# A change to a kernel

A Trainium2 kernel in raw Bass. Each change is traced through the code before it is run; then its result is given, and at the end why.

## The inputs

The reference program's inputs, by name, type and shape:

~~~text
r_dense_t: float32 [2048, 256]
ids: int32 [2048, 26]
tbl_0: float32 [125000, 64]
tbl_1: float32 [125000, 64]
tbl_2: float32 [12500, 64]
tbl_3: float32 [125000, 64]
tbl_4: float32 [1250, 64]
tbl_5: float32 [1000, 64]
tbl_6: float32 [12500, 64]
tbl_7: float32 [1250, 64]
tbl_8: float32 [1000, 64]
tbl_9: float32 [1000, 64]
tbl_10: float32 [1000, 64]
tbl_11: float32 [1000, 64]
tbl_12: float32 [1250, 64]
tbl_13: float32 [1250, 64]
tbl_14: float32 [1000, 64]
tbl_15: float32 [1250, 64]
tbl_16: float32 [12500, 64]
tbl_17: float32 [12500, 64]
tbl_18: float32 [12500, 64]
tbl_19: float32 [1000, 64]
tbl_20: float32 [12500, 64]
tbl_21: float32 [1000, 64]
tbl_22: float32 [1000, 64]
tbl_23: float32 [12500, 64]
tbl_24: float32 [1000, 64]
tbl_25: float32 [12500, 64]
W_top1: float32 [768, 512]
b_top1: float32 [512]
W_top2: float32 [512, 256]
b_top2: float32 [256]
W_top3: float32 [256, 1]
L0_rec_Wd: float32 [128, 256]
L0_rec_gd: float32 [128]
L0_rec_bd: float32 [128]
L0_rec_Ws: float32 [128, 64]
L0_rec_gs: float32 [128]
L0_rec_bs: float32 [128]
L0_rec_Wsi: float32 [32, 26]
L0_rec_gsi: float32 [32]
L0_rec_bsi: float32 [32]
L0_rec_Wl: float32 [512, 528]
L0_rec_gl: float32 [512]
L0_rec_bl: float32 [512]
~~~

## The kernel

This version passes the check below. Parts that the changes do not touch are left out, as marked.

~~~python
import concourse.bass as bass
import numpy as np
from concourse import mybir
from contextlib import ExitStack
BATCH = 2048
NF = 26
DSP = 64
E = 128
PROJ = 32
DD = 256
MAXD = 512
USED = 384
H1, H2 = 512, 256
EPS = 1e-5
P = 128
TILE = 128
TILES = BATCH // TILE
GROUP = 4
CHUNK = 4 * GROUP
CHUNKS = TILE // CHUNK
ROWS = GROUP * NF
ZK = 6
BLOCKS = [(q, PROJ - 1 - q) for q in range(0, PROJ - ZK + 1, ZK)]
REST_AT = sum(n for _, n in BLOCKS)
REST_Q = ZK * len(BLOCKS)
COLS = REST_Q + ZK
X_AT, ONE_AT = PROJ, PROJ + 1
SUM_STEP, ONE_STEP = ONE_AT - REST_Q, ONE_AT - REST_Q + 1
WCUT = 64
assert REST_AT + PROJ == P - 1 and REST_Q == PROJ - 2 and REST_AT >= WCUT and ONE_STEP < ZK
UK = USED // P
DK = DD // P
PIECES = [(0, 4), (4, 7), (7, 10), (10, 13)]
SLOTS = TILE // 4
MOVES = len(BLOCKS) + 2
_FIELDS = [("ident", P), ("ident_sum", P), ("delta_p", ZK * PROJ), ("delta_q", ZK * PROJ), ("bsi_p", ZK),
# ... lines 37 to 39 left out
FIELD = {}
NPAR = 0
# ... lines 42 to 44 left out
def build(nc, tables, ids, params, bs_row, dense_t, wl, w1, w2, out):
    fp32 = mybir.dt.float32
    i32 = mybir.dt.int32
    f32r = mybir.dt.float32r
    ALU = mybir.AluOpType
    ACT = mybir.ActivationFunctionType
    AX = mybir.AxisListType
    with ExitStack() as ctx:
        def sb(name, shape, dt=fp32):
            return ctx.enter_context(nc.sbuf_tensor(name, shape, dt))
        def bank(name):
            return ctx.enter_context(nc.psum_tensor(name, [P, 512], fp32))
        def sem(name):
            return ctx.enter_context(nc.semaphore(name))
# ... lines 59 to 62 left out
        dense_sb = sb("dense_sb", [P, DK, BATCH])
        wl_hi = sb("wl_hi", [P, ZK, MAXD], f32r)
        wl_lo = sb("wl_lo", [P, ZK, MAXD], f32r)
# ... lines 66 to 71 left out
        eps_sb = sb("eps_sb", [P, 1])
# ... lines 73 to 75 left out
        x_rs = sb("x_rs", [P, TILES])
        x_t = sb("x_t", [P, BATCH])
        x_sum = sb("x_sum", [P, TILES, ZK])
        sum_dram = nc.dram_tensor("sum_dram", (TILES, TILE, ZK), fp32).ap()
        idx = [sb(f"idx{i}", [P, NF], i32) for i in range(2)]
        emb = [sb(f"emb{i}", [P, NF, DSP]) for i in range(2)]
        emb_t = [sb(f"emb_t{i}", [P, TILE, NF]) for i in range(2)]
        feat = [sb(f"feat{i}", [P, TILE, COLS]) for i in range(2)]
        sq_y = [sb(f"sq_y{i}", [P, 512]) for i in range(2)]
        ss_y = [sb(f"ss_y{i}", [P, 4]) for i in range(2)]
        sd_y = [sb(f"sd_y{i}", [P, 4]) for i in range(2)]
        rs_y = [sb(f"rs_y{i}", [P, 4]) for i in range(2)]
        y_sb = [sb(f"y_sb{i}", [P, 4, E]) for i in range(2)]
# ... lines 89 to 94 left out
        z_hi = sb("z_hi", [P, ZK, TILE], f32r)
        z_lo = sb("z_lo", [P, ZK, TILE], f32r)
        z_dram = [nc.dram_tensor(f"z_dram{i}", (4, PROJ, COLS // ZK, SLOTS * ZK), fp32).ap() for i in range(2)]
        zn = sb("zn", [P, USED])
        l_stats = sb("l_stats", [P, 6])
        l_mv = sb("l_mv", [P, 2])
        l_sd = sb("l_sd", [P, 1])
        l_rs = sb("l_rs", [P, 1])
        zn_t = sb("zn_t", [P, UK, TILE])
        h1_t = sb("h1_t", [P, H1 // P, TILE])
        h2_t = sb("h2_t", [P, H2 // P, TILE])
        out_sb = sb("out_sb", [1, BATCH])
        pair_sum, pair_q = (zn_t[:, :, :].rearrange("p a b -> p (a b)")[:, i * ZK * PROJ:(i + 1) * ZK * PROJ]
                            .rearrange("p (k r) -> p k r", k=ZK) for i in range(2))
        xn = feat[0][:, :, :].rearrange("p a b -> p (a b)")[:, 0:BATCH].rearrange("p (t e) -> p t e", t=TILES)
        p_y = [bank(f"p_y{i}") for i in range(2)]
        p_u = [bank(f"p_u{i}") for i in range(2)]
        p_z = [bank(f"p_z{i}") for i in range(2)]
        p_t = bank("p_t")
        p_o = bank("p_o")
        def F(name, lo=0, hi=P):
            a, b = FIELD[name]
            return par[lo:hi, a:b]
        s_par = sem("s_par")
        s_dense = sem("s_dense")
        s_wl = sem("s_wl")
        s_w12 = sem("s_w12")
        s_bsrow = sem("s_bsrow")
        s_idx = [sem(f"s_idx{i}") for i in range(2)]
        s_gather = [sem(f"s_gather{i}") for i in range(2)]
        s_start = sem("s_start")
        s_clear = sem("s_clear")
        s_xmm = sem("s_xmm")
# ... lines 128 to 148 left out
        s_ssy = sem("s_ssy")
        s_sdy = sem("s_sdy")
        s_rsy = sem("s_rsy")
        s_ysb = sem("s_ysb")
        s_u = sem("s_u")
# ... lines 154 to 159 left out
        s_zs = sem("s_zs")
        s_tr = sem("s_tr")
        s_embt = sem("s_embt")
# ... lines 163 to 165 left out
        s_zlo = sem("s_zlo")
        s_l = sem("s_l")
        s_lst = sem("s_lst")
        s_lmv = sem("s_lmv")
        s_lsd = sem("s_lsd")
        s_lrs = sem("s_lrs")
        s_zn = sem("s_zn")
        s_zt = sem("s_zt")
        s_znt = sem("s_znt")
# ... lines 175 to 179 left out
        s_osb = sem("s_osb")
        s_out = sem("s_out")
        block = ctx.enter_context(nc.Block())
        def need(eng, s, value):
            if not isinstance(value, int) or value > 0:
                eng.wait_ge(s, value)
        def over_tiles(eng, tile):
            for t in (0, 1):
                tile(t, t, 0)
            with eng.Fori(1, TILES // 2 - 1) as i:
                for par_ in range(2):
                    tile(i * 2 + par_, None, i, par_)
            for t in range(TILES - 2, TILES + 2):
                tile(t, t, t // 2)
        COMBINE, NORM, INTERACT = 1, 2, 4
        def piece_chunk(known):
            return 4 if known == 0 else 3
        def there(known, c, lag=0):
            return known is None or 0 <= known * CHUNKS + c - lag < TILES * CHUNKS
        @block.sync
        def _(sp):
            sp.dma_start(idx[0][:, :], ids[0:TILE, :]).then_inc(s_idx[0], 16)
            sp.dma_start(par[:, :], params).then_inc(s_par, 16)
            sp.dma_start(idx[1][:, :], ids[TILE:2 * TILE, :]).then_inc(s_idx[1], 16)
            sp.dma_start(dense_sb[:, :, :], dense_t.rearrange("(k p) b -> p k b", p=P)).then_inc(s_dense, 16)
            sp.dma_start(wl_sb[:, :, :], wl).then_inc(s_wl, 16)
            for b in range(2):
                sp.dma_start(y_sb[b][ROWS:ROWS + 1, :, :], bs_row).then_inc(s_bsrow, 16)
            sp.dma_start(w1_sb[:, 0:UK, :],
                         w1[0:USED, :].rearrange("(k p) n -> p k n", p=P)).then_inc(s_w12, 16)
            sp.dma_start(w1_sb[:, UK:UK + DK, :],
                         w1[MAXD:MAXD + DD, :].rearrange("(k p) n -> p k n", p=P)).then_inc(s_w12, 16)
            sp.dma_start(w2_sb[:, :, :], w2.rearrange("(k p) n -> p k n", p=P)).then_inc(s_w12, 16)
            sp.wait_ge(s_xs, 1)
            sp.dma_start(sum_dram.rearrange("t b k -> b t k"), x_sum[:, :, :]).then_inc(s_sumd, 16)
            sp.wait_ge(s_sumd, 16)
            sums = sum_dram.rearrange("t b k -> t (b k)")
            def held(value):
                return value if isinstance(value, int) else sp.snap(value)
            def tile(t, known, uses, b=None):
                b = known % 2 if b is None else b
                if known is None or known + 2 < TILES:
                    row, gathered = held((t + 2) * TILE), held((uses + 1) * (16 * NF))
                    sp.wait_ge(s_gather[b], gathered)
                    sp.dma_start(idx[b][:, :], ids[bass.ds(row, TILE), :]).then_inc(s_idx[b], 16)
                if known is None or 1 <= known <= TILES:
                    o = 1 - b
                    staged, row = held(t * CHUNKS), held(t - 1)
                    need(sp, s_zs, staged)
                    sp.dma_start(z_dram[o].rearrange("g p j n -> (g p) (j n)"),
                                 z_stage[o][:, :, :, :].rearrange("p j i q -> p (j i q)")).then_inc(s_zd, 16)
                    sp.wait_ge(s_zd, t * 16)
                    src = z_dram[o].rearrange("g p j n -> p j g n")
                    dst = z_k[o][:, :, :, :].rearrange("p g i q -> p g (i q)")
                    at = 0
                    for j, (q, n) in enumerate(BLOCKS):
                        sp.dma_start(dst[at:at + n, :, :], src[q + 1:q + 1 + n, j, :, :]).then_inc(s_zk[o], 16)
                        at += n
                    sp.dma_start(dst[at:at + PROJ, :, :], src[:, len(BLOCKS), :, :]).then_inc(s_zk[o], 16)
                    sp.dma_start(dst[P - 1:P, :, :].rearrange("p g n -> p (g n)"),
                                 sums[bass.ds(row, 1), :]).then_inc(s_zk[o], 16)
            over_tiles(sp, tile)
            sp.wait_ge(s_osb, TILES)
            sp.dma_start(out.rearrange("b a -> a b"), out_sb[:, :]).then_inc(s_out, 16)
            sp.wait_ge(s_out, 16)
        @block.gpsimd
        def _(pool):
            def tile(t, known, uses, b=None):
                if known is not None and known >= TILES:
                    return
                b = known % 2 if b is None else b
                pool.wait_ge(s_idx[b], (uses + 1) * 16)
                need(pool, s_tr, (t - 1) * len(PIECES))
                pool.sem_inc(s_start, 1)
                for n in range(NF):
                    pool.indirect_dma_start(
                        emb[b][:, n, :], None, tables[n],
                        bass.IndirectOffsetOnAxis(ap=idx[b][:, n:n + 1], axis=0)).then_inc(s_gather[b], 16)
            over_tiles(pool, tile)
        @block.tensor
        def _(pe):
            banks = [p_y[0], p_y[1], p_u[0], p_u[1]]
            pe.wait_ge(s_par, 16)
            pe.wait_ge(s_dense, 16)
# ... lines 264 to 271 left out
            pe.wait_ge(s_cen, 2)
            pe.matmul(p_o[:, 0:P], F("ident_sum", 0, ROWS), wsi_c[0:ROWS, :], start=True, stop=True).then_inc(s_wsimm, 1)
            pe.wait_ge(s_wl, 16)
            pe.wait_ge(s_fold, 7)
# ... lines 276 to 282 left out
            for q in range(4):
                for i in range(4):
                    last = pe.transpose(xbanks[q][:, i * TILE:i * TILE + TILE], xn[:, 4 * q + i, :], F("ident"))
                last.then_inc(s_xtr, 1)
            def transposes(t, b, k, uses):
                if k == 0:
                    pe.wait_ge(s_gather[b], (uses + 1) * (16 * NF))
                need(pe, s_embt, (t * len(PIECES) + k) * 2)
                a, z = PIECES[k]
                for n in range(a, z):
                    last = pe.transpose(p_t[:, (n - a) * TILE:(n - a + 1) * TILE],
                                        emb[b][:, 2 * n:2 * n + 2, :].rearrange("p n d -> p (n d)"), F("ident"))
                last.then_inc(s_tr, 1)
            for k in range(len(PIECES)):
                transposes(0, 0, k, 0)
            pe.wait_ge(s_bsrow, 32)
            def project(s, c, b):
                for g in range(4):
                    e0 = g * SLOTS + c * GROUP
                    last = pe.matmul(p_y[c % 2][0:ROWS, g * E:g * E + E],
                                     emb_t[b][:, e0:e0 + GROUP, :].rearrange("p a b -> p (a b)"),
                                     ws_c[:, :], start=True, stop=True)
                last.then_inc(s_y, 1)
            def combine(c):
                for g in range(4):
                    last = pe.matmul(p_u[c % 2][:, g * P:g * P + P], y_sb[c % 2][0:ROWS + 1, g, :],
                                     wsi_c[0:ROWS + 1, :], start=True, stop=True)
                last.then_inc(s_u, 1)
            def interact(c, b):
                for e in range(CHUNK):
                    i, g = e // 4, e % 4
                    v = feat[b][:, g * SLOTS + c * GROUP + i, :]
                    last = pe.matmul(p_z[c % 2][32 * g:32 * g + 32, i * COLS:(i + 1) * COLS],
                                     v[:, 0:PROJ], v, start=True, stop=True)
                last.then_inc(s_z, 1)
            def layer(lhs, rhs, first=False, final=False):
                for k in range(ZK):
                    last = pe.matmul(p_o[:, :], lhs[:, k, :], rhs[:, k, :],
                                     start=first and k == 0, stop=final and k == ZK - 1)
                if final:
                    last.then_inc(s_l, 1)
            def tile(t, known, uses, b=None):
                live = known is None or known < TILES
# ... lines 326 to 330 left out
                for c in range(CHUNKS):
# ... lines 332 to 337 left out
                    if there(known, c, INTERACT):
                        if known == 0 and c == INTERACT:
                            pe.wait_ge(s_wadd, 2)
                        need(pe, s_feat, s - 3)
                        need(pe, s_zs, s - 5)
                        interact((c - INTERACT) % CHUNKS, b if c >= INTERACT else o)
                    if c == 3 and known == 0:
                        pe.wait_ge(s_clear, 1)
                        pe.wait_ge(s_wsi, 1)
                        pe.wait_ge(s_xt, 4)
                        for n in range(TILES):
                            last = pe.matmul(p_o[:, n:n + 1], x_t[:, n * TILE:(n + 1) * TILE], ones[:, :],
                                             start=True, stop=True)
                        last.then_inc(s_xsmm, 1)
                    if c in (3, 4) and prev2:
                        if c == 3:
                            pe.wait_ge(s_w12, 48)
                            pe.wait_ge(s_znt, (t - 1) * UK)
                        for m in range(2 * (c - 3), 2 * (c - 2)):
                            for k in range(UK + DK):
                                rhs = zn_t[:, k, :] if k < UK else dense_sb[:, k - UK, bass.ds((t - 2) * TILE, TILE)]
                                last = pe.matmul(p_o[:, m * TILE:(m + 1) * TILE], w1_sb[:, k, m * P:(m + 1) * P],
                                                 rhs, start=(k == 0), stop=(k == UK + DK - 1))
                        if c == 4:
                            last.then_inc(s_h1, 1)
                    if c == 5 and prev2:
                        pe.wait_ge(s_h1t, (t - 1) * (H1 // P))
                        for m in range(H2 // P):
                            for k in range(H1 // P):
                                last = pe.matmul(p_o[:, m * TILE:(m + 1) * TILE], w2_sb[:, k, m * P:(m + 1) * P],
                                                 h1_t[:, k, :], start=(k == 0), stop=(k == H1 // P - 1))
                        last.then_inc(s_h2, 1)
                    if c == 6 and prev:
                        pe.wait_ge(s_zhi, t)
                        pe.wait_ge(s_wlo, ZK)
                        need(pe, s_h2t, t - 1)
                        layer(z_hi, wl_hi, first=True)
                        layer(z_hi, wl_lo)
                    if c == 7 and prev:
                        pe.wait_ge(s_zlo, t)
                        layer(z_lo, wl_hi, final=True)
                    k = c - piece_chunk(known)
                    if 0 <= k < len(PIECES) and nxt:
                        nuses = (known + 1) // 2 if known is not None else uses + b
                        transposes(t + 1, o, k, nuses)
                    if c == 7 and prev2:
                        pe.wait_ge(s_h2t, t - 1)
                        pe.wait_ge(s_embt, min(t + 2, TILES) * 2 * len(PIECES) if known is not None
                                   else (t + 2) * (2 * len(PIECES)))
                        for k in range(H2 // P):
# ... lines 388 to 390 left out
                    if there(known, c, COMBINE):
                        need(pe, s_ysb, s)
                        need(pe, s_feat, s - 2)
                        combine((c - COMBINE) % CHUNKS)
                    if c == 1 and prev2:
                        pe.wait_ge(s_zn, t - 1)
                        need(pe, s_osb, t - 2)
                        for k in range(UK):
                            last = pe.transpose(p_t[:, k * TILE:(k + 1) * TILE], zn[:, k * P:(k + 1) * P], F("ident"))
                        last.then_inc(s_zt, 1)
            over_tiles(pe, tile)
        @block.scalar
        def _(act):
            act.wait_ge(s_clear, 1)
            act.wait_ge(s_xmv, TILES)
            act.activation(x_sd[:, :], x_mv[:, :, 1], ACT.Sqrt, bias=eps_sb[:, 0:1]).then_inc(s_xsd, 1)
            xbanks = [p_y[0], p_y[1], p_u[0], p_u[1]]
            for q in range(4):
                act.wait_ge(s_xtr, q + 1)
                act.activation(x_t[:, 512 * q:512 * q + 512], xbanks[q][:, :], ACT.Identity,
                               scale=F("gd"), bias=F("bd")).then_inc(s_xt, 1)
            def land(t, k, b):
                need(act, s_tr, t * len(PIECES) + k + 1)
                a, z = PIECES[k]
                src = p_t[:, 0:(z - a) * TILE].rearrange("p (n b) -> p n b", n=z - a)
                for h in range(2):
                    dst = emb_t[b][64 * h:64 * h + 64, :, 2 * a + h:2 * z:2].rearrange("p b n -> p n b")
                    act.activation(dst, src[64 * h:64 * h + 64, :, :], ACT.Copy).then_inc(s_embt, 1)
            act.wait_ge(s_clear, 3)
            for k in range(len(PIECES)):
                land(0, k, 0)
            def tile(t, known, uses, b=None):
# ... lines 423 to 428 left out
                for c in range(CHUNKS):
# ... lines 430 to 435 left out
                    if live:
                        need(act, s_y, s + 1)
                        need(act, s_rsy, s - 1)
                        for g in range(4):
                            last = act.activation(sq_y[q][0:ROWS, g * E:g * E + E], p_y[q][0:ROWS, g * E:g * E + E],
                                                  ACT.Square, accum_out=ss_y[q][0:ROWS, g:g + 1])
                        last.then_inc(s_ssy, 1)
                    if there(known, c, NORM):
                        need(act, s_ssu, s - 1)
                        need(act, s_rsu, s - 3)
                        act.activation(sd_u[q][:, :], ss_u[q][:, :], ACT.Sqrt, scale=1.0 / PROJ,
                                       bias=eps_sb[:, 0:1]).then_inc(s_sdu, 1)
                    if live:
                        need(act, s_ssy, s + 1)
                        act.activation(sd_y[q][0:ROWS, :], ss_y[q][0:ROWS, :], ACT.Sqrt, scale=1.0 / E,
                                       bias=eps_sb[0:ROWS, 0:1]).then_inc(s_sdy, 1)
                    if there(known, c, INTERACT):
                        zb = b if c >= INTERACT else o
                        zc = (c - INTERACT) % CHUNKS
                        need(act, s_z, s - 3)
                        if zc == 0:
                            need(act, s_zk[zb], uses * (16 * MOVES))
                        act.activation(
                            z_stage[zb][:, :, zc * GROUP:(zc + 1) * GROUP, :].rearrange("p j i q -> p i j q"),
                            p_z[q][:, 0:GROUP * COLS].rearrange("p (i j q) -> p i j q", i=GROUP, q=ZK),
                            ACT.Copy).then_inc(s_zs, 1)
                    if c == 3 and known == 0:
                        act.wait_ge(s_xsmm, 1)
                        act.activation(x_sum[:, :, SUM_STEP], p_o[:, 0:TILES], ACT.Copy).then_inc(s_xs, 1)
                    if known == 0 and c < ZK:
                        act.wait_ge(s_wls, ZK)
                        act.wait_ge(s_wadd, 2)
                        act.activation(wl_hi[:, c, :], wl_sb[:, c, :], ACT.Copy).then_inc(s_whi, 1)
                    if c == 2 and prev2:
                        act.wait_ge(s_zt, t - 1)
                        need(act, s_h1, t - 2)
                        for k in range(UK):
                            act.activation(zn_t[:, k, :], p_t[:, k * TILE:(k + 1) * TILE], ACT.Identity,
                                           scale=F("gl")[:, k:k + 1], bias=F("bl")[:, k:k + 1]).then_inc(s_znt, 1)
                    if c == 4 and prev2:
                        act.wait_ge(s_h1, t - 1)
                        need(act, s_h2, t - 2)
                        for m in range(H1 // P):
                            act.activation(h1_t[:, m, :], p_o[:, m * TILE:(m + 1) * TILE], ACT.Relu,
                                           bias=F("b1")[:, m:m + 1]).then_inc(s_h1t, 1)
                    if c == 0 and prev2:
                        act.wait_ge(s_lmv, t - 1)
                        act.activation(l_sd[:, :], l_mv[:, 1:2], ACT.Sqrt, bias=eps_sb[:, 0:1]).then_inc(s_lsd, 1)
                    if c == 5 and prev:
                        spread = (known + 1) // 2 if known is not None else uses + b
                        act.wait_ge(s_zk[o], spread * (16 * MOVES))
                        need(act, s_l, t - 1)
                        act.activation(z_hi[:, :, :].rearrange("p k n -> p n k"),
                                       z_k[o][:, :, :, :].rearrange("p g i k -> p (g i) k"), ACT.Copy).then_inc(s_zhi, 1)
# ... lines 490 to 494 left out
        def _(v):
            v.memset(ones[:, :], 1.0)
            v.memset(x_sum[:, :, :], 1.0)
            v.memset(eps_sb[:, :], EPS).then_inc(s_clear, 1)
            v.memset(emb_t[0][:, :, :], 0.0).then_inc(s_clear, 1)
            v.wait_ge(s_par, 16)
# ... lines 501 to 503 left out
            v.wait_ge(s_mean, 2)
            v.tensor_scalar(means[:, 0:1], means[:, 0:1], 1.0 / E, None, ALU.mult).then_inc(s_mean, 1)
            v.tensor_scalar(means[:, 2:6], means[:, 2:6], 1.0 / PROJ, None, ALU.mult).then_inc(s_mean, 1)
            v.wait_ge(s_mean, 4)
            v.tensor_scalar(ws_c[:, :], F("ws"), means[:, 0:1], None, ALU.subtract).then_inc(s_cen, 1)
            v.tensor_tensor(wsi_c[:, :].rearrange("p (g q) -> p g q", g=GROUP), wsi3,
                            means[:, 2:6].unsqueeze(2).to_broadcast([P, GROUP, PROJ]), ALU.subtract).then_inc(s_cen, 1)
            v.memset(fold[:, :, :, :], 0.0).then_inc(s_fold, 1)
            v.wait_ge(s_fold, 1)
            lo = REST_AT - WCUT
            S = pair_sum
            v.tensor_tensor(S, F("delta_p").rearrange("p (k r) -> p k r", k=ZK),
                            F("bsi_q").unsqueeze(2).to_broadcast([P, ZK, PROJ]), ALU.mult).then_inc(s_fold, 1)
            v.tensor_tensor(pair_q, F("delta_q").rearrange("p (k r) -> p k r", k=ZK),
                            F("bsi_p").unsqueeze(2).to_broadcast([P, ZK, PROJ]), ALU.mult).then_inc(s_fold, 1)
            v.wait_ge(s_fold, 3)
            v.tensor_tensor(S, S, pair_q, ALU.add).then_inc(s_fold, 1)
# ... lines 521 to 524 left out
            v.scalar_tensor_tensor(fold[:, 1, :, P - WCUT - 1], F("bsi_p"), float(E), F("bsi_q"),
                                   ALU.mult, ALU.mult).then_inc(s_fold, 1)
            v.tensor_tensor(gg[:, :], F("gsi_p"), F("gsi_q"), ALU.mult).then_inc(s_fold, 1)
            v.memset(emb_t[1][:, :, :], 0.0).then_inc(s_clear, 1)
            banks = [p_y[0], p_y[1], p_u[0], p_u[1]]
            for t in range(TILES):
                if t % 4 == 0:
                    v.wait_ge(s_xmm, t // 4 + 1)
                v.bn_stats(x_stats[:, t, :], banks[t // 4][:, t % 4 * E:t % 4 * E + E]).then_inc(s_xstat, 1)
            for t in range(TILES):
                v.wait_ge(s_xstat, t + 1)
                v.bn_aggr(x_mv[:, t, :], x_stats[:, t, :]).then_inc(s_xmv, 1)
            v.wait_ge(s_wsimm, 1)
            v.wait_ge(s_cen, 2)
            v.tensor_copy(wsi_c[:, :], p_o[:, 0:P]).then_inc(s_wsi, 1)
            v.wait_ge(s_xsd, 1)
            v.reciprocal(x_rs[:, :], x_sd[:, :]).then_inc(s_xrs, 1)
            v.wait_ge(s_xrs, 1)
            for t in range(TILES):
                v.tensor_scalar(xn[:, t, :], banks[t // 4][:, t % 4 * E:t % 4 * E + E], x_mv[:, t, 0:1],
                                x_rs[:, t:t + 1], ALU.subtract, ALU.mult).then_inc(s_xn, 1)
            v.wait_ge(s_foldmm, 1)
            for k, added in ((SUM_STEP, p_z[0]), (ONE_STEP, p_z[1])):
                v.scalar_tensor_tensor(wl_sb[WCUT:P, k, :], wl_sb[WCUT:P, k, :], gg[WCUT:P, k:k + 1],
                                       added[WCUT:P, :], ALU.mult, ALU.add).then_inc(s_wadd, 1)
            for k in range(ZK):
                top = WCUT if k in (SUM_STEP, ONE_STEP) else P
                v.tensor_scalar(wl_sb[0:top, k, :], wl_sb[0:top, k, :], gg[0:top, k:k + 1], None,
                                ALU.mult).then_inc(s_wls, 1)
            v.wait_ge(s_xtr, 4)
            for b in range(2):
                v.memset(feat[b][:, :, ONE_AT:COLS], 1.0)
            def tile(t, known, uses, b=None):
# ... lines 558 to 562 left out
                for c in range(CHUNKS):
                    s = t * CHUNKS + c
                    q = c % 2
                    if c == 0 and prev2:
                        v.wait_ge(s_l, t - 1)
                        v.bn_stats(l_stats[:, :], p_o[:, :]).then_inc(s_lst, 1)
                        v.wait_ge(s_lst, t - 1)
                    if there(known, c, NORM):
                        need(v, s_squ, s - 1)
                        v.tensor_reduce(ss_u[q][:, :], sq_u[q][:, :].rearrange("p (b q) -> p b q", b=CHUNK),
                                        AX.X, ALU.add).then_inc(s_ssu, 1)
                    if c == 0 and prev2:
                        v.bn_aggr(l_mv[:, :], l_stats[:, :]).then_inc(s_lmv, 1)
                    if there(known, c, NORM):
                        fc = (c - NORM) % CHUNKS
                        fb = b if c >= NORM else o
                        need(v, s_sdu, s - 1)
                        v.reciprocal(rs_u[q][:, :], sd_u[q][:, :]).then_inc(s_rsu, 1)
                        if fc == 0:
                            need(v, s_z, (t - 1) * CHUNKS)
# ... lines 583 to 587 left out
                        v.tensor_tensor(dst[:, :, fc, :, :],
                                        p_u[q][:, :].rearrange("p (g i q) -> p g i q", g=4, i=GROUP),
                                        rs_u[q][:, :].rearrange("p (g i) -> p g i", g=4).unsqueeze(3)
                                        .to_broadcast([P, 4, GROUP, PROJ]), ALU.mult).then_inc(s_feat, 1)
                    if live:
                        need(v, s_sdy, s + 1)
                        v.reciprocal(rs_y[q][0:ROWS, :], sd_y[q][0:ROWS, :]).then_inc(s_rsy, 1)
                        need(v, s_rsy, s + 1)
                        need(v, s_u, s - 1)
                        for g in range(4):
                            last = v.scalar_tensor_tensor(
                                y_sb[q][0:ROWS, g, :], p_y[q][0:ROWS, g * E:g * E + E], rs_y[q][0:ROWS, g:g + 1],
                                F("gs", 0, ROWS), ALU.mult, ALU.mult)
                        last.then_inc(s_ysb, 1)
                    if known == 0 and 1 <= c <= ZK:
                        v.wait_ge(s_whi, c)
                        v.tensor_tensor(wl_lo[:, c - 1, :], wl_sb[:, c - 1, :], wl_hi[:, c - 1, :].bitcast(fp32),
                                        ALU.subtract).then_inc(s_wlo, 1)
                    if c == 0 and prev2:
                        v.wait_ge(s_lsd, t - 1)
                        v.reciprocal(l_rs[:, :], l_sd[:, :]).then_inc(s_lrs, 1)
                        v.wait_ge(s_lrs, t - 1)
                        v.tensor_scalar(zn[:, :], p_o[:, 0:USED], l_mv[:, 0:1], l_rs[:, 0:1],
                                        ALU.subtract, ALU.mult).then_inc(s_zn, 1)
                    if c == 5 and prev2:
                        v.wait_ge(s_h2, t - 1)
                        for m in range(H2 // P):
                            last = v.tensor_scalar(h2_t[:, m, :], p_o[:, m * TILE:(m + 1) * TILE],
                                                   F("b2")[:, m:m + 1], 0.0, ALU.add, ALU.max)
                        last.then_inc(s_h2t, 1)
                    if c == 6 and prev:
                        v.wait_ge(s_zhi, t)
                        v.tensor_tensor(z_lo[:, :, :].rearrange("p k n -> p n k"),
                                        z_k[o][:, :, :, :].rearrange("p g i k -> p (g i) k"),
                                        z_hi[:, :, :].bitcast(fp32).rearrange("p k n -> p n k"),
                                        ALU.subtract).then_inc(s_zlo, 1)
                    if c == 7 and prev2:
                        v.wait_ge(s_o, t - 1)
                        v.tensor_copy(out_sb[0:1, bass.ds((t - 2) * TILE, TILE)], p_t[0:1, 0:TILE]).then_inc(s_osb, 1)
            over_tiles(v, tile)
def kernel(**inputs):
    import concourse.bacc as _bacc
# ... lines 630 to 638 left out
    delta = {n: np.zeros((P, ZK, PROJ), f32) for n in ("delta_p", "delta_q")}
    def pair(row, step, p, q):
        wl[row, step] = wlT[tri[p + 1, q + 1]]
        for kind, at in (("p", p), ("q", q)):
            lay["gsi_" + kind][row, step] = gsi[at]
            lay["bsi_" + kind][row, step] = bsi[at]
            delta["delta_" + kind][row, step, at] = 1.0
    row = 0
# ... lines 647 to 657 left out
    prm = np.zeros((P, NPAR), f32)
    def put(name, value, rows=slice(None)):
        lo, hi = FIELD[name]
        prm[rows, lo:hi] = value
# ... lines 662 to 670 left out
    put("gsi_free", np.tile(gsi, (P, 1)))
# ... lines 672 to 676 left out
    put("gs", np.tile(a["L0_rec_gs"], (P, 1)))
# ... lines 678 to 687 left out
    arrays.update(
        ids_dram=a["ids"], params_dram=prm,
        bs_dram=np.tile(a["L0_rec_bs"], (1, 4)).reshape(1, 4, E),
        dense_dram=np.ascontiguousarray(a["r_dense_t"].T), wl_dram=wl,
        w1_dram=a["W_top1"], w2_dram=a["W_top2"])
    ap = {k: nc.dram_tensor(k, x.shape, mybir.dt.from_np(x.dtype), kind="ExternalInput").ap()
          for k, x in arrays.items()}
    out = nc.dram_tensor("out_dram", (BATCH, 1), mybir.dt.float32, kind="ExternalOutput").ap()
# ... lines 696 to 700 left out
~~~

## The check

Each version is built for the chip and then run in the instruction-level simulator with its race detector on. The run must end, and the outputs must be finite and agree with the reference within bounds. A version can fail by a data race, a semaphore race, a deadlock, NaN or inf, wrong values, a read of memory that it has not written, or a refusal by the build. The simulator fills memory that was never written with NaN and refuses most reads of bytes that still belong to an earlier tile.

## Change 1, to the kernel above

~~~diff
--- before.py
+++ after.py
@@ -77,6 +77,7 @@
         x_t = sb("x_t", [P, BATCH])
         x_sum = sb("x_sum", [P, TILES, ZK])
         sum_dram = nc.dram_tensor("sum_dram", (TILES, TILE, ZK), fp32).ap()
+        idx_all = sb("idx_all", [P, TILES, NF], i32)
         idx = [sb(f"idx{i}", [P, NF], i32) for i in range(2)]
         emb = [sb(f"emb{i}", [P, NF, DSP]) for i in range(2)]
         emb_t = [sb(f"emb_t{i}", [P, TILE, NF]) for i in range(2)]
@@ -103,7 +104,7 @@
         zn_t = sb("zn_t", [P, UK, TILE])
         h1_t = sb("h1_t", [P, H1 // P, TILE])
         h2_t = sb("h2_t", [P, H2 // P, TILE])
-        out_sb = sb("out_sb", [1, BATCH])
+        out_sb = dense_sb[0:1, 0, :]
         pair_sum, pair_q = (zn_t[:, :, :].rearrange("p a b -> p (a b)")[:, i * ZK * PROJ:(i + 1) * ZK * PROJ]
                             .rearrange("p (k r) -> p k r", k=ZK) for i in range(2))
         xn = feat[0][:, :, :].rearrange("p a b -> p (a b)")[:, 0:BATCH].rearrange("p (t e) -> p t e", t=TILES)
@@ -120,8 +121,9 @@
         s_wl = sem("s_wl")
         s_w12 = sem("s_w12")
         s_bsrow = sem("s_bsrow")
-        s_idx = [sem(f"s_idx{i}") for i in range(2)]
-        s_gather = [sem(f"s_gather{i}") for i in range(2)]
+        s_idxall = [sem(f"s_idxall{i}") for i in range(2)]
+        s_gather = [[sem(f"s_gather{i}_{k}") for k in range(len(PIECES))] for i in range(2)]
+        s_idx = sem("s_idx")
         s_start = sem("s_start")
         s_clear = sem("s_clear")
         s_xmm = sem("s_xmm")
@@ -194,13 +196,16 @@
         COMBINE, NORM, INTERACT = 1, 2, 4
         def piece_chunk(known):
             return 4 if known == 0 else 3
+        def rows_of(k):
+            return 16 * 2 * (PIECES[k][1] - PIECES[k][0])
         def there(known, c, lag=0):
             return known is None or 0 <= known * CHUNKS + c - lag < TILES * CHUNKS
         @block.sync
         def _(sp):
-            sp.dma_start(idx[0][:, :], ids[0:TILE, :]).then_inc(s_idx[0], 16)
+            by_tile = ids.rearrange("(t p) n -> p t n", p=P)
+            sp.dma_start(idx_all[:, 0:1, :], by_tile[:, 0:1, :]).then_inc(s_idxall[0], 16)
             sp.dma_start(par[:, :], params).then_inc(s_par, 16)
-            sp.dma_start(idx[1][:, :], ids[TILE:2 * TILE, :]).then_inc(s_idx[1], 16)
+            sp.dma_start(idx_all[:, 1:TILES, :], by_tile[:, 1:TILES, :]).then_inc(s_idxall[1], 16)
             sp.dma_start(dense_sb[:, :, :], dense_t.rearrange("(k p) b -> p k b", p=P)).then_inc(s_dense, 16)
             sp.dma_start(wl_sb[:, :, :], wl).then_inc(s_wl, 16)
             for b in range(2):
@@ -218,10 +223,6 @@
                 return value if isinstance(value, int) else sp.snap(value)
             def tile(t, known, uses, b=None):
                 b = known % 2 if b is None else b
-                if known is None or known + 2 < TILES:
-                    row, gathered = held((t + 2) * TILE), held((uses + 1) * (16 * NF))
-                    sp.wait_ge(s_gather[b], gathered)
-                    sp.dma_start(idx[b][:, :], ids[bass.ds(row, TILE), :]).then_inc(s_idx[b], 16)
                 if known is None or 1 <= known <= TILES:
                     o = 1 - b
                     staged, row = held(t * CHUNKS), held(t - 1)
@@ -240,7 +241,7 @@
                                  sums[bass.ds(row, 1), :]).then_inc(s_zk[o], 16)
             over_tiles(sp, tile)
             sp.wait_ge(s_osb, TILES)
-            sp.dma_start(out.rearrange("b a -> a b"), out_sb[:, :]).then_inc(s_out, 16)
+            sp.dma_start(out.rearrange("b a -> a b"), out_sb).then_inc(s_out, 16)
             sp.wait_ge(s_out, 16)
         @block.gpsimd
         def _(pool):
@@ -248,13 +249,17 @@
                 if known is not None and known >= TILES:
                     return
                 b = known % 2 if b is None else b
-                pool.wait_ge(s_idx[b], (uses + 1) * 16)
+                if known is not None and known < 2:
+                    pool.wait_ge(s_idxall[known], 16)
                 need(pool, s_tr, (t - 1) * len(PIECES))
+                pool.tensor_copy(idx[b][:, :], idx_all[:, t, :]).then_inc(s_idx, 1)
+                pool.wait_ge(s_idx, t + 1)
                 pool.sem_inc(s_start, 1)
-                for n in range(NF):
-                    pool.indirect_dma_start(
-                        emb[b][:, n, :], None, tables[n],
-                        bass.IndirectOffsetOnAxis(ap=idx[b][:, n:n + 1], axis=0)).then_inc(s_gather[b], 16)
+                for k, (a, z) in enumerate(PIECES):
+                    for n in range(2 * a, 2 * z):
+                        pool.indirect_dma_start(
+                            emb[b][:, n, :], None, tables[n],
+                            bass.IndirectOffsetOnAxis(ap=idx[b][:, n:n + 1], axis=0)).then_inc(s_gather[b][k], 16)
             over_tiles(pool, tile)
         @block.tensor
         def _(pe):
@@ -285,9 +290,10 @@
                     last = pe.transpose(xbanks[q][:, i * TILE:i * TILE + TILE], xn[:, 4 * q + i, :], F("ident"))
                 last.then_inc(s_xtr, 1)
             def transposes(t, b, k, uses):
+                pe.wait_ge(s_gather[b][k], (uses + 1) * rows_of(k))
+                need(pe, s_embt, (t * len(PIECES) + k) * 2)
                 if k == 0:
-                    pe.wait_ge(s_gather[b], (uses + 1) * (16 * NF))
-                need(pe, s_embt, (t * len(PIECES) + k) * 2)
+                    need(pe, s_osb, t - 3)
                 a, z = PIECES[k]
                 for n in range(a, z):
                     last = pe.transpose(p_t[:, (n - a) * TILE:(n - a + 1) * TILE],
@@ -340,6 +346,8 @@
                             pe.wait_ge(s_wadd, 2)
                         need(pe, s_feat, s - 3)
                         need(pe, s_zs, s - 5)
+                        if c == 4 and prev2:
+                            pe.wait_ge(s_znt, (t - 1) * UK)
                         interact((c - INTERACT) % CHUNKS, b if c >= INTERACT else o)
                     if c == 3 and known == 0:
                         pe.wait_ge(s_clear, 1)
@@ -349,33 +357,40 @@
                             last = pe.matmul(p_o[:, n:n + 1], x_t[:, n * TILE:(n + 1) * TILE], ones[:, :],
                                              start=True, stop=True)
                         last.then_inc(s_xsmm, 1)
-                    if c in (3, 4) and prev2:
-                        if c == 3:
+                    if c == 0 and prev2:
+                        layer(z_hi, wl_lo)
+                    if c == 1 and prev2:
+                        pe.wait_ge(s_zlo, t - 1)
+                        layer(z_lo, wl_hi, final=True)
+                    if c == 3 and prev2:
+                        pe.wait_ge(s_zn, t - 1)
+                        pe.wait_ge(s_zs, s - 4)
+                        for k in range(UK):
+                            last = pe.transpose(p_z[0][:, k * TILE:(k + 1) * TILE], zn[:, k * P:(k + 1) * P], F("ident"))
+                        last.then_inc(s_zt, 1)
+                    if c in (4, 5) and prev2:
+                        if c == 4:
                             pe.wait_ge(s_w12, 48)
                             pe.wait_ge(s_znt, (t - 1) * UK)
-                        for m in range(2 * (c - 3), 2 * (c - 2)):
+                        for m in range(2 * (c - 4), 2 * (c - 3)):
                             for k in range(UK + DK):
                                 rhs = zn_t[:, k, :] if k < UK else dense_sb[:, k - UK, bass.ds((t - 2) * TILE, TILE)]
                                 last = pe.matmul(p_o[:, m * TILE:(m + 1) * TILE], w1_sb[:, k, m * P:(m + 1) * P],
                                                  rhs, start=(k == 0), stop=(k == UK + DK - 1))
-                        if c == 4:
+                        if c == 5:
                             last.then_inc(s_h1, 1)
-                    if c == 5 and prev2:
+                    if c == 6 and prev2:
                         pe.wait_ge(s_h1t, (t - 1) * (H1 // P))
                         for m in range(H2 // P):
                             for k in range(H1 // P):
                                 last = pe.matmul(p_o[:, m * TILE:(m + 1) * TILE], w2_sb[:, k, m * P:(m + 1) * P],
                                                  h1_t[:, k, :], start=(k == 0), stop=(k == H1 // P - 1))
                         last.then_inc(s_h2, 1)
-                    if c == 6 and prev:
+                    if c == 7 and prev:
                         pe.wait_ge(s_zhi, t)
                         pe.wait_ge(s_wlo, ZK)
                         need(pe, s_h2t, t - 1)
                         layer(z_hi, wl_hi, first=True)
-                        layer(z_hi, wl_lo)
-                    if c == 7 and prev:
-                        pe.wait_ge(s_zlo, t)
-                        layer(z_lo, wl_hi, final=True)
                     k = c - piece_chunk(known)
                     if 0 <= k < len(PIECES) and nxt:
                         nuses = (known + 1) // 2 if known is not None else uses + b
@@ -392,12 +407,6 @@
                         need(pe, s_ysb, s)
                         need(pe, s_feat, s - 2)
                         combine((c - COMBINE) % CHUNKS)
-                    if c == 1 and prev2:
-                        pe.wait_ge(s_zn, t - 1)
-                        need(pe, s_osb, t - 2)
-                        for k in range(UK):
-                            last = pe.transpose(p_t[:, k * TILE:(k + 1) * TILE], zn[:, k * P:(k + 1) * P], F("ident"))
-                        last.then_inc(s_zt, 1)
             over_tiles(pe, tile)
         @block.scalar
         def _(act):
@@ -440,15 +449,18 @@
                             last = act.activation(sq_y[q][0:ROWS, g * E:g * E + E], p_y[q][0:ROWS, g * E:g * E + E],
                                                   ACT.Square, accum_out=ss_y[q][0:ROWS, g:g + 1])
                         last.then_inc(s_ssy, 1)
+                    if c == 2 and prev2:
+                        act.wait_ge(s_lmv, t - 1)
+                        act.activation(l_sd[:, :], l_mv[:, 1:2], ACT.Sqrt, bias=eps_sb[:, 0:1]).then_inc(s_lsd, 1)
+                    if live:
+                        need(act, s_ssy, s + 1)
+                        act.activation(sd_y[q][0:ROWS, :], ss_y[q][0:ROWS, :], ACT.Sqrt, scale=1.0 / E,
+                                       bias=eps_sb[0:ROWS, 0:1]).then_inc(s_sdy, 1)
                     if there(known, c, NORM):
                         need(act, s_ssu, s - 1)
                         need(act, s_rsu, s - 3)
                         act.activation(sd_u[q][:, :], ss_u[q][:, :], ACT.Sqrt, scale=1.0 / PROJ,
                                        bias=eps_sb[:, 0:1]).then_inc(s_sdu, 1)
-                    if live:
-                        need(act, s_ssy, s + 1)
-                        act.activation(sd_y[q][0:ROWS, :], ss_y[q][0:ROWS, :], ACT.Sqrt, scale=1.0 / E,
-                                       bias=eps_sb[0:ROWS, 0:1]).then_inc(s_sdy, 1)
                     if there(known, c, INTERACT):
                         zb = b if c >= INTERACT else o
                         zc = (c - INTERACT) % CHUNKS
@@ -466,21 +478,18 @@
                         act.wait_ge(s_wls, ZK)
                         act.wait_ge(s_wadd, 2)
                         act.activation(wl_hi[:, c, :], wl_sb[:, c, :], ACT.Copy).then_inc(s_whi, 1)
-                    if c == 2 and prev2:
+                    if c == 3 and prev2:
                         act.wait_ge(s_zt, t - 1)
                         need(act, s_h1, t - 2)
                         for k in range(UK):
-                            act.activation(zn_t[:, k, :], p_t[:, k * TILE:(k + 1) * TILE], ACT.Identity,
+                            act.activation(zn_t[:, k, :], p_z[0][:, k * TILE:(k + 1) * TILE], ACT.Identity,
                                            scale=F("gl")[:, k:k + 1], bias=F("bl")[:, k:k + 1]).then_inc(s_znt, 1)
-                    if c == 4 and prev2:
+                    if c == 5 and prev2:
                         act.wait_ge(s_h1, t - 1)
                         need(act, s_h2, t - 2)
                         for m in range(H1 // P):
                             act.activation(h1_t[:, m, :], p_o[:, m * TILE:(m + 1) * TILE], ACT.Relu,
                                            bias=F("b1")[:, m:m + 1]).then_inc(s_h1t, 1)
-                    if c == 0 and prev2:
-                        act.wait_ge(s_lmv, t - 1)
-                        act.activation(l_sd[:, :], l_mv[:, 1:2], ACT.Sqrt, bias=eps_sb[:, 0:1]).then_inc(s_lsd, 1)
                     if c == 5 and prev:
                         spread = (known + 1) // 2 if known is not None else uses + b
                         act.wait_ge(s_zk[o], spread * (16 * MOVES))
@@ -563,16 +572,30 @@
                 for c in range(CHUNKS):
                     s = t * CHUNKS + c
                     q = c % 2
-                    if c == 0 and prev2:
-                        v.wait_ge(s_l, t - 1)
-                        v.bn_stats(l_stats[:, :], p_o[:, :]).then_inc(s_lst, 1)
+                    if c == 2 and prev2:
                         v.wait_ge(s_lst, t - 1)
                     if there(known, c, NORM):
                         need(v, s_squ, s - 1)
                         v.tensor_reduce(ss_u[q][:, :], sq_u[q][:, :].rearrange("p (b q) -> p b q", b=CHUNK),
                                         AX.X, ALU.add).then_inc(s_ssu, 1)
-                    if c == 0 and prev2:
+                    if c == 2 and prev2:
                         v.bn_aggr(l_mv[:, :], l_stats[:, :]).then_inc(s_lmv, 1)
+                    if live:
+                        need(v, s_sdy, s + 1)
+                        v.reciprocal(rs_y[q][0:ROWS, :], sd_y[q][0:ROWS, :]).then_inc(s_rsy, 1)
+                        need(v, s_rsy, s + 1)
+                        need(v, s_u, s - 1)
+                        for g in range(4):
+                            last = v.scalar_tensor_tensor(
+                                y_sb[q][0:ROWS, g, :], p_y[q][0:ROWS, g * E:g * E + E], rs_y[q][0:ROWS, g:g + 1],
+                                F("gs", 0, ROWS), ALU.mult, ALU.mult)
+                        last.then_inc(s_ysb, 1)
+                    if c == 2 and prev2:
+                        v.wait_ge(s_lsd, t - 1)
+                        v.reciprocal(l_rs[:, :], l_sd[:, :]).then_inc(s_lrs, 1)
+                        v.wait_ge(s_lrs, t - 1)
+                        v.tensor_scalar(zn[:, :], p_o[:, 0:USED], l_mv[:, 0:1], l_rs[:, 0:1],
+                                        ALU.subtract, ALU.mult).then_inc(s_zn, 1)
                     if there(known, c, NORM):
                         fc = (c - NORM) % CHUNKS
                         fb = b if c >= NORM else o
@@ -589,27 +612,14 @@
                                         p_u[q][:, :].rearrange("p (g i q) -> p g i q", g=4, i=GROUP),
                                         rs_u[q][:, :].rearrange("p (g i) -> p g i", g=4).unsqueeze(3)
                                         .to_broadcast([P, 4, GROUP, PROJ]), ALU.mult).then_inc(s_feat, 1)
-                    if live:
-                        need(v, s_sdy, s + 1)
-                        v.reciprocal(rs_y[q][0:ROWS, :], sd_y[q][0:ROWS, :]).then_inc(s_rsy, 1)
-                        need(v, s_rsy, s + 1)
-                        need(v, s_u, s - 1)
-                        for g in range(4):
-                            last = v.scalar_tensor_tensor(
-                                y_sb[q][0:ROWS, g, :], p_y[q][0:ROWS, g * E:g * E + E], rs_y[q][0:ROWS, g:g + 1],
-                                F("gs", 0, ROWS), ALU.mult, ALU.mult)
-                        last.then_inc(s_ysb, 1)
                     if known == 0 and 1 <= c <= ZK:
                         v.wait_ge(s_whi, c)
                         v.tensor_tensor(wl_lo[:, c - 1, :], wl_sb[:, c - 1, :], wl_hi[:, c - 1, :].bitcast(fp32),
                                         ALU.subtract).then_inc(s_wlo, 1)
-                    if c == 0 and prev2:
-                        v.wait_ge(s_lsd, t - 1)
-                        v.reciprocal(l_rs[:, :], l_sd[:, :]).then_inc(s_lrs, 1)
-                        v.wait_ge(s_lrs, t - 1)
-                        v.tensor_scalar(zn[:, :], p_o[:, 0:USED], l_mv[:, 0:1], l_rs[:, 0:1],
-                                        ALU.subtract, ALU.mult).then_inc(s_zn, 1)
-                    if c == 5 and prev2:
+                    if c == 1 and prev2:
+                        v.wait_ge(s_l, t - 1)
+                        v.bn_stats(l_stats[:, :], p_o[:, :]).then_inc(s_lst, 1)
+                    if c == 6 and prev2:
                         v.wait_ge(s_h2, t - 1)
                         for m in range(H2 // P):
                             last = v.tensor_scalar(h2_t[:, m, :], p_o[:, m * TILE:(m + 1) * TILE],
@@ -623,7 +633,7 @@
                                         ALU.subtract).then_inc(s_zlo, 1)
                     if c == 7 and prev2:
                         v.wait_ge(s_o, t - 1)
-                        v.tensor_copy(out_sb[0:1, bass.ds((t - 2) * TILE, TILE)], p_t[0:1, 0:TILE]).then_inc(s_osb, 1)
+                        v.tensor_copy(dense_sb[0:1, 0, bass.ds((t - 2) * TILE, TILE)], p_t[0:1, 0:TILE]).then_inc(s_osb, 1)
             over_tiles(v, tile)
 def kernel(**inputs):
     import concourse.bacc as _bacc
~~~

### Trace

1. Diff in order.
- New `idx_all` [P,16,26] i32; the separate `out_sb` becomes `dense_sb[0:1, 0, :]`.
- Semaphores: `s_idxall` x2, `s_gather` 2x4, one `s_idx`.
- sync: two index loads up front, the per-tile index load removed, output from the alias.
- gpsimd: `tensor_copy` idx_all to idx[b]; gathers count per piece.
- `transposes`: per-piece gather wait, and `s_osb >= t-3` at k 0.
- PE: the interact at c 4 waits `s_znt`; `layer` is split over c 7, next c 0 and c 1; zn transposes go to `p_z[0]` at c 3 with waits on `s_zn` and `s_zs`; h1 at c 4, 5; h2 at c 6; the c 1 transposes into `p_t` and their `s_osb` wait go.
- ACT: l_sd at c 2, sd_y before sd_u, zn_t at c 3 from `p_z[0]`, h1_t at c 5.
- Vector: bn_stats at c 1, bn_aggr/l_rs/zn at c 2, y_sb before feat, h2_t at c 6, output into dense_sb.

2. Space: idx_all adds 16*26*4 = 1664 B and 8192 B of out_sb go, so use shrinks. Semaphores: four go, eleven come. The remaining printed names are far below 256.

3. Is idx[b] overwritten under a running gather? For tile t the pool waits `s_tr >= (t-1)*4`, so all four pieces of tile t-2 were transposed, and each waited its gather count. t=2 waits 4, t=15 waits 56. The copy is followed by `pool.wait_ge(s_idx, t + 1)`, so the gathers see new indices. idx_all slots 1..15 are covered by the wait of known 1. The copy is SBUF to SBUF int32, legal on GpSimd. Its index `t` is a loop expression in the middle trips; whether the builder takes it without `ds` is not printed.

4. Gather counts: pieces 4,3,3,3 give 128,96,96,96 per use. The wait is `(uses + 1) * rows_of(k)`, the full total of all issued in that slot, and the next use cannot start before s_tr. Partial completions cannot satisfy it.

5. Does the output alias destroy dense data? Vector writes row 0, k 0, columns of tile t-2 after `s_o >= t-1`. The h1 matmuls reading those columns precede h1_t, h2 and the output matmul in that chain. Other tiles use other columns. Closed by `v.wait_ge(s_o, t - 1)`.

6. p_t reuse. At tile T the call has t'=T+1 and waits `s_osb >= T-2`, exactly the copy made at tile T-1, c 7. At T=15, 16, 17 no transposes run, so that wait is absent. The c 7 output matmul still has `pe.wait_ge(s_h2t, t - 1)`; Vector raises that at c 6 of T, later in its FIFO than the copy at c 7 of T-1. The Trainium skill's VectorE page has the next op starting only once the pipe is empty, so the read is over. Ordered.

7. Split layer on p_o. T=1 c 7: first pass with start. T=2 c 0: `layer(z_hi, wl_lo)`; c 1: waits `s_zlo >= 1`, final, s_l = 1. Nothing printed writes p_o between. z_hi is rewritten at c 5 after `s_l >= t-1`, z_lo at c 6 after s_zhi. The last one is T=16 c 7, then T=17 c 0, 1. The group remains intact.

8. LN chain at T, c 1 and 2. bn_stats at c 1 waits s_l T-1, raised by PE in c 1 before combine. At c 2: Vector waits s_lst, reduces, bn_aggr gives s_lmv. ACT squares y, waits s_lmv, gives s_lsd, then sd_y. Vector waits s_sdy, writes y_sb, waits s_lsd, writes zn. ACT sd_u needs s_ssu, raised earlier on Vector. No cycle. y_sb needs `s_u >= s-1`, combine issued at iteration s-1, whose `s_feat >= s-3` is met although feat now comes later.

9. Can zn be overwritten before its transposes? They are at c 3 of T-1; Vector writes at c 2 of T after s_l from PE's c 1 of T. PE completes in order. Safe.

10. p_z[0] at c 3. The interact at c 2 wrote chunk 8T-2 to bank 0; it is staged when s_zs reaches 8T-1. With s = 8T+3, `pe.wait_ge(s_zs, s - 4)` asks 8T-1, exact. T=2: 15. T=8: 63. ACT reads p_z[0] after s_zt, and the c 4 interact waits `(t - 1) * UK` on s_znt. For the main tiles the bank is protected.

11. Tail of that wait. Is it reachable at T=17, and can it be met? prev2's definition is left out in PE, but sync waits `s_osb >= TILES`, raised once per prev2 tile with `(t - 2) * TILE` columns; 16 outputs need T=2..17, so prev2 holds at 17. At T=16, s = 131, the wait is 127. At T=17, s = 139, the wait is 135.

12. Who raises s_zs? Only the staging ACTIVATE, under `there(known, c, INTERACT)`, true while `known * CHUNKS + c - 4 < 128`. Chunks 0..127 give 128 increments; the last is at T=16, c 3. No other printed line increments it, and sync's greatest demand is `t * CHUNKS` = 128 at T=16. The neighbouring `need(pe, s_zs, s - 5)` sits inside the `there` guard, so never goes past; the new wait has no guard and no min. PE's own assignment of s is left out; the offsets `s - 3` and `s - 5` match Vector's printed `s = t * CHUNKS + c`. So PE stands at 135 against 128.

13. Consequence: s_zt never reaches 16, ACT waits at its c 3, Vector at c 6 on s_h2, and sync on s_osb 16 with 15.

14. Remaining: zn_t is rewritten after `s_h1 >= t-2`; h1_t after `s_h2 >= t-2`; h2 overwrites p_o after s_h1t; the first layer pass follows `s_h2t >= t-1`. The w1 matmuls on p_o follow s_znt, which follows zn's reading of p_o. All ordered.

15. Ranking: the steady-state exchanges close. The wait for 135 on a semaphore that ends at 128 is met in the last tile on every schedule. Forecast: PE hangs in tile 17, chunk 3. The residual doubts are the builder's handling of `idx_all[:, t, :]` and the lines left out.

Verdict before the run: it deadlocks (chance of passing: 4 in 100).

### Result

The version deadlocked.

~~~text
DeadlockException: Deadlock detected!
simulate(): machine quiescent with 14 timeline(s) still parked — deadlock:
  The program has branches, so an instruction said to be still to come may never run.
  Core 0: PE is stuck at I-2780 (Matmult, kernel.py:369): s_zs (Sem151) is 128 and must be >= 135. Everything found on this core that adds to it has run; ACT I-3848 (Activation, kernel.py:470) is the last in program order.
  Core 0: ACT is stuck at I-3866 (EventSemaphore, just before kernel.py:485): s_zt (Sem165) is 15 and must be >= 16. PE I-2782 (Matmult, kernel.py:369) would add 1, but comes 2 instructions after I-2780, where PE is stuck.
  Core 0: DVE is stuck at I-4849 (TensorScalarPtr, kernel.py:625): s_h2 (Sem169) is 15 and must be >= 16. PE I-2813 (Matmult, kernel.py:386) would add 1, but comes 31 instructions after I-2780, where PE is stuck.
  Core 0: PL is stuck at I
~~~

## Trying a fix

Steps 11 and 12 found this fault: PE's stop at I-2780 is the unguarded `pe.wait_ge(s_zs, s - 4)` of tile 17, with `s_zs` at 128 against 135. ACT, DVE follow as step 13 says; PL's line is cut. A repair must cap the wait at `TILES * CHUNKS`.

~~~diff
--- before.py
+++ after.py
@@ -365,5 +365,5 @@
                     if c == 3 and prev2:
                         pe.wait_ge(s_zn, t - 1)
-                        pe.wait_ge(s_zs, s - 4)
+                        pe.wait_ge(s_zs, min(s - 4, TILES * CHUNKS) if known is not None else s - 4)
                         for k in range(UK):
                             last = pe.transpose(p_z[0][:, k * TILE:(k + 1) * TILE], zn[:, k * P:(k + 1) * P], F("ident"))
~~~

Tile 17 now asks for 128, which the last staging supplies, so `s_zt` can reach 16. Tile 16 still asks for 127 and the middle trips are unchanged, so `p_z[0]` keeps its protection. No space or semaphore is added. What remains is a race, or wrong values, that the deadlock hid at the tail, and the left-out lines. The other new waits have suppliers through tile 17, so a pass is expected. Chance of passing: 88 in 100.

The patched version passed the check.

The run confirms the cause, and the hidden race that the forecast allowed for did not appear; the patched version was not run on a chip. "A repair must cap the wait" is too strong: leaving it out in tile 17 would also do, since PE's tile 16 wait for 127 already covers chunk 126, the last staged from `p_z[0]`, and its tile 16 wait on `s_znt` covers ACT's later reads of that bank (that form was not run). The patch cures the fault and gives up nothing. No other printed wait needs the cap.

## Why change 1 failed

The demanded value must not exceed the total that the semaphore ever receives; that follows from the code's arithmetic. Before the change the zn transposes wrote `p_t` and needed no wait on `s_zs`, and PE's wait on it, `need(pe, s_zs, s - 5)`, sat under the `there` guard.

A chip would hang too (not run): the Trainium skill's page on debugging hangs lists unsatisfiable semaphore waits as a cause.

The trace in hindsight. The forecast was right, and by the true cause. Steps 11 and 12 decided it, and step 13's chain appeared in the message. The result settles two doubts: the build accepted `idx_all[:, t, :]`, and PE's s and prev2, whose lines are left out, behave in tile 17 as inferred. Step 13's sync standing on `s_osb` is not in the part of the message that is printed. Step 6 rests p_t's safety on Vector's queue order and states the VectorE page's rule too broadly: the same page has an instruction that is not held start before the pipe is empty. The patched version passed the race detector with that order, which settles nothing for a chip.

To carry over. When a software pipeline gains a wait in a stage that runs in drain tiles, compute its value for the last tile and compare it with the semaphore's total, especially if the producer's guard ends earlier than the waiter's.
